# Rescheduling of the activation-table load and of the last query group's high/low split in the two attention blocks

A Trainium2 kernel in raw Bass, reviewed for correctness before it was run.

## The reference

~~~python
import numpy as np
import jax
import jax.numpy as jnp
def _softmax(x, axis=-1):
    return jax.nn.softmax(x, axis=axis)
def _gelu(x):
    return jax.nn.gelu(x, approximate=True)
def _silu(x):
    return jax.nn.silu(x)
def _sigmoid(x):
    return jax.nn.sigmoid(x)
def _layernorm(x, axis=-1, eps=1e-05):
    m = jnp.mean(x, axis=axis, keepdims=True)
    v = jnp.var(x, axis=axis, keepdims=True)
    return (x - m) / jnp.sqrt(v + eps)
def _scatter_add(tgt, idx, src, axis=0):
    return tgt.at[idx].add(src)
def _segment_sum(src, seg, n):
    return jax.ops.segment_sum(src, seg, n)
kernel_name = 'mk_xattn_ffn_d2_seqx_r8_cf6c20'
def setup_inputs(seed: int=0):
    np.random.seed(seed)
    _w = jnp.asarray
    def _rec_inputs():
        import jax
        import jax.numpy as jnp
        _rk = jax.random.key(seed)
        x = -0.0002928 + 1 * jax.random.normal(jax.random.fold_in(_rk, 1), (2, 512, 128), jnp.float32)
        _lenS = 512 - jax.random.randint(jax.random.fold_in(_rk, 7), (2,), 0, max(1, 512 // 4) + 1, jnp.int32)
        _lenS2 = 77 - jax.random.randint(jax.random.fold_in(_rk, 8), (2,), 0, max(1, 77 // 4) + 1, jnp.int32)
        _ctx_1024P = jax.random.normal(jax.random.fold_in(_rk, 11), (2, 16, 128), jnp.float32)
        _ctx_1024c = jax.random.dirichlet(jax.random.fold_in(_rk, 511), 0.3 * jnp.ones((16,), jnp.float32), (2, 77))
        _ctx_1024t = jnp.einsum('bsk,bkd->bsd', _ctx_1024c, _ctx_1024P)
        _ctx_1024t = _ctx_1024t * jax.lax.rsqrt(jnp.mean(jnp.square(_ctx_1024t)) + 1e-12) * 0.953939
        ctx_1024 = -1.39393e-06 + 0.999914 * (_ctx_1024t + 0.3 * jax.random.normal(jax.random.fold_in(_rk, 611), (2, 77, 128), jnp.float32))
        return (x, ctx_1024)
    x, ctx_1024 = _rec_inputs()
    def _L0_xattn_setup():
        import jax, jax.numpy as jnp
        import numpy as np
        D_MODEL = 128
        NUM_HEADS = 16
        HEAD_DIM = D_MODEL // NUM_HEADS
        SCALE = HEAD_DIM ** (-0.5)
        BIAS_LEN = 128
        ROPE_BASE = 10000.0
        LN_EPS = 1e-05
        def _layernorm(x, gamma, beta):
            mu = jnp.mean(x, axis=-1, keepdims=True)
            var = jnp.mean(jnp.square(x - mu), axis=-1, keepdims=True)
            return (x - mu) * jax.lax.rsqrt(var + LN_EPS) * gamma + beta
        def _rope(x, cos, sin):
            half = HEAD_DIM // 2
            c = cos[None, None, :, :]
            s = sin[None, None, :, :]
            x_even, x_odd = (x[..., :half], x[..., half:])
            return jnp.concatenate([x_even * c - x_odd * s, x_even * s + x_odd * c], axis=-1)
        def _temporal_bias(L_q, L_kv):
            pos = jnp.arange(BIAS_LEN, dtype=jnp.float32)
            dist = jnp.abs(pos[None, :] - pos[:, None])
            bias = jnp.exp(-dist * 0.1) - dist * 0.05
            if L_q <= BIAS_LEN and L_kv <= BIAS_LEN:
                return bias[:L_q, :L_kv]
            return jax.image.resize(bias, (L_q, L_kv), method='bilinear')
        key = jax.random.key(seed)
        ks = jax.random.split(key, 8)
        B, Lq, Lkv = (8, 64, 64)
        return {'decoder_hidden': jax.random.normal(ks[0], (B, Lq, D_MODEL), jnp.float32), 'encoder_output': jax.random.normal(ks[1], (B, Lkv, D_MODEL), jnp.float32), 'Wqkv': jax.random.normal(ks[2], (3 * D_MODEL, D_MODEL), jnp.float32) * 0.02, 'Wout': jax.random.normal(ks[3], (D_MODEL, D_MODEL), jnp.float32) * 0.02, 'b_out': jnp.zeros((D_MODEL,), jnp.float32), 'Wgate': jax.random.normal(ks[4], (D_MODEL, D_MODEL), jnp.float32) * 0.02, 'b_gate': jnp.zeros((D_MODEL,), jnp.float32), 'gamma': jnp.ones((D_MODEL,), jnp.float32), 'beta': jnp.zeros((D_MODEL,), jnp.float32)}
    _L0_xattn_all = _L0_xattn_setup()
    _L0_xattn_in = {k: v for k, v in _L0_xattn_all.items() if k in ('Wqkv', 'Wout', 'b_out', 'Wgate', 'b_gate', 'gamma', 'beta')}
    del _L0_xattn_all
    def _L0_ffn_setup():
        import jax, jax.numpy as jnp
        import numpy as np
        TOP_K = 2
        TEMP = 1.0
        key = jax.random.key(seed)
        ks = jax.random.split(key, 5)
        B, S, D, E = (4, 256, 128, 8)
        F = 4 * D
        x = jax.random.normal(ks[0], (B, S, D), dtype=jnp.float32)
        Wg = jax.random.normal(ks[1], (D, E), dtype=jnp.float32) * (1.0 / np.sqrt(D))
        bg = jnp.zeros((E,), dtype=jnp.float32)
        W1 = jax.random.normal(ks[2], (E, D, F), dtype=jnp.float32) * (1.0 / np.sqrt(D))
        b1 = jnp.zeros((E, F), dtype=jnp.float32)
        W2 = jax.random.normal(ks[3], (E, F, D), dtype=jnp.float32) * (1.0 / np.sqrt(F))
        b2 = jnp.zeros((E, D), dtype=jnp.float32)
        return {'x': x, 'Wg': Wg, 'bg': bg, 'W1': W1, 'b1': b1, 'W2': W2, 'b2': b2}
    _L0_ffn_all = _L0_ffn_setup()
    _L0_ffn_in = {k: v for k, v in _L0_ffn_all.items() if k in ('Wg', 'bg', 'W1', 'b1', 'W2', 'b2')}
    del _L0_ffn_all
    def _L1_xattn_setup():
        import jax, jax.numpy as jnp
        import numpy as np
        D_MODEL = 128
        N_HEADS = 16
        D_K = D_MODEL // N_HEADS
        key = jax.random.key(seed)
        ks = jax.random.split(key, 11)
        B, L, S = (2, 256, 256)
        scale = 1.0 / np.sqrt(D_MODEL)
        return {'x_q': jax.random.normal(ks[0], (B, L, D_MODEL), jnp.float32), 'x_k': jax.random.normal(ks[1], (B, S, D_MODEL), jnp.float32), 'x_v': jax.random.normal(ks[2], (B, S, D_MODEL), jnp.float32), 'W_Q': jax.random.normal(ks[3], (D_MODEL, D_MODEL), jnp.float32) * scale, 'b_Q': jax.random.normal(ks[4], (D_MODEL,), jnp.float32) * 0.01, 'W_K': jax.random.normal(ks[5], (D_MODEL, D_MODEL), jnp.float32) * scale, 'b_K': jax.random.normal(ks[6], (D_MODEL,), jnp.float32) * 0.01, 'W_V': jax.random.normal(ks[7], (D_MODEL, D_MODEL), jnp.float32) * scale, 'b_V': jax.random.normal(ks[8], (D_MODEL,), jnp.float32) * 0.01, 'W_O': jax.random.normal(ks[9], (D_MODEL, D_MODEL), jnp.float32) * scale, 'b_O': jax.random.normal(ks[10], (D_MODEL,), jnp.float32) * 0.01}
    _L1_xattn_all = _L1_xattn_setup()
    _L1_xattn_in = {k: v for k, v in _L1_xattn_all.items() if k in ('W_Q', 'b_Q', 'W_K', 'b_K', 'W_V', 'b_V', 'W_O', 'b_O')}
    del _L1_xattn_all
    def _L1_ffn_setup():
        import jax, jax.numpy as jnp
        import numpy as np
        NUM_EXPERTS = 8
        TOP_K = 2
        CAP_RATIO = 1.25
        INIT_STD = 0.02
        key = jax.random.key(seed)
        k1, k2, k3, k4 = jax.random.split(key, 4)
        B, T, H, F = (4, 256, 128, 512)
        x = jax.random.normal(k1, (B, T, H), jnp.float32)
        router_w = jax.random.normal(k2, (NUM_EXPERTS, H), jnp.float32) * INIT_STD
        w1 = jax.random.normal(k3, (NUM_EXPERTS, H, F), jnp.float32) * INIT_STD
        w2 = jax.random.normal(k4, (NUM_EXPERTS, F, H), jnp.float32) * INIT_STD
        return {'x': x, 'router_w': router_w, 'w1': w1, 'w2': w2}
    _L1_ffn_all = _L1_ffn_setup()
    _L1_ffn_in = {k: v for k, v in _L1_ffn_all.items() if k in ('router_w', 'w1', 'w2')}
    del _L1_ffn_all
    return {'x': x, 'ctx_1024': ctx_1024, 'L0_xattn_Wqkv': _L0_xattn_in['Wqkv'], 'L0_xattn_Wout': _L0_xattn_in['Wout'], 'L0_xattn_b_out': _L0_xattn_in['b_out'], 'L0_xattn_Wgate': _L0_xattn_in['Wgate'], 'L0_xattn_b_gate': _L0_xattn_in['b_gate'], 'L0_xattn_gamma': _L0_xattn_in['gamma'], 'L0_xattn_beta': _L0_xattn_in['beta'], 'L0_ffn_Wg': _L0_ffn_in['Wg'], 'L0_ffn_bg': _L0_ffn_in['bg'], 'L0_ffn_W1': _L0_ffn_in['W1'], 'L0_ffn_b1': _L0_ffn_in['b1'], 'L0_ffn_W2': _L0_ffn_in['W2'], 'L0_ffn_b2': _L0_ffn_in['b2'], 'L1_xattn_W_Q': _L1_xattn_in['W_Q'], 'L1_xattn_b_Q': _L1_xattn_in['b_Q'], 'L1_xattn_W_K': _L1_xattn_in['W_K'], 'L1_xattn_b_K': _L1_xattn_in['b_K'], 'L1_xattn_W_V': _L1_xattn_in['W_V'], 'L1_xattn_b_V': _L1_xattn_in['b_V'], 'L1_xattn_W_O': _L1_xattn_in['W_O'], 'L1_xattn_b_O': _L1_xattn_in['b_O'], 'L1_ffn_router_w': _L1_ffn_in['router_w'], 'L1_ffn_w1': _L1_ffn_in['w1'], 'L1_ffn_w2': _L1_ffn_in['w2']}
def reference(x, ctx_1024, L0_xattn_Wqkv, L0_xattn_Wout, L0_xattn_b_out, L0_xattn_Wgate, L0_xattn_b_gate, L0_xattn_gamma, L0_xattn_beta, L0_ffn_Wg, L0_ffn_bg, L0_ffn_W1, L0_ffn_b1, L0_ffn_W2, L0_ffn_b2, L1_xattn_W_Q, L1_xattn_b_Q, L1_xattn_W_K, L1_xattn_b_K, L1_xattn_W_V, L1_xattn_b_V, L1_xattn_W_O, L1_xattn_b_O, L1_ffn_router_w, L1_ffn_w1, L1_ffn_w2):
    import jax
    import jax.numpy as jnp
    def _L0_xattn_ref(decoder_hidden, encoder_output, Wqkv, Wout, b_out, Wgate, b_gate, gamma, beta):
        import jax, jax.numpy as jnp
        import numpy as np
        D_MODEL = 128
        NUM_HEADS = 16
        HEAD_DIM = D_MODEL // NUM_HEADS
        SCALE = HEAD_DIM ** (-0.5)
        BIAS_LEN = 128
        ROPE_BASE = 10000.0
        LN_EPS = 1e-05
        def _layernorm(x, gamma, beta):
            mu = jnp.mean(x, axis=-1, keepdims=True)
            var = jnp.mean(jnp.square(x - mu), axis=-1, keepdims=True)
            return (x - mu) * jax.lax.rsqrt(var + LN_EPS) * gamma + beta
        def _rope(x, cos, sin):
            half = HEAD_DIM // 2
            c = cos[None, None, :, :]
            s = sin[None, None, :, :]
            x_even, x_odd = (x[..., :half], x[..., half:])
            return jnp.concatenate([x_even * c - x_odd * s, x_even * s + x_odd * c], axis=-1)
        def _temporal_bias(L_q, L_kv):
            pos = jnp.arange(BIAS_LEN, dtype=jnp.float32)
            dist = jnp.abs(pos[None, :] - pos[:, None])
            bias = jnp.exp(-dist * 0.1) - dist * 0.05
            if L_q <= BIAS_LEN and L_kv <= BIAS_LEN:
                return bias[:L_q, :L_kv]
            return jax.image.resize(bias, (L_q, L_kv), method='bilinear')
        B, L_q, _ = decoder_hidden.shape
        L_kv = encoder_output.shape[1]
        residual = decoder_hidden
        q_in = _layernorm(decoder_hidden, gamma, beta)
        kv_in = _layernorm(encoder_output, gamma, beta)
        q = q_in @ Wqkv[:D_MODEL].T
        k = kv_in @ Wqkv[D_MODEL:2 * D_MODEL].T
        v = kv_in @ Wqkv[2 * D_MODEL:].T
        q = q.reshape(B, L_q, NUM_HEADS, HEAD_DIM).transpose(0, 2, 1, 3)
        k = k.reshape(B, L_kv, NUM_HEADS, HEAD_DIM).transpose(0, 2, 1, 3)
        v = v.reshape(B, L_kv, NUM_HEADS, HEAD_DIM).transpose(0, 2, 1, 3)
        L = max(L_q, L_kv)
        inv_freq = 1.0 / ROPE_BASE ** (jnp.arange(0, HEAD_DIM, 2, dtype=jnp.float32) / HEAD_DIM)
        freqs = jnp.arange(L, dtype=jnp.float32)[:, None] * inv_freq[None, :]
        cos, sin = (jnp.cos(freqs), jnp.sin(freqs))
        q = _rope(q, cos[:L_q], sin[:L_q])
        k = _rope(k, cos[:L_kv], sin[:L_kv])
        scores = jnp.einsum('bhqd,bhkd->bhqk', q, k) * SCALE
        scores = scores + _temporal_bias(L_q, L_kv)[None, None, :, :]
        attn = jax.nn.softmax(scores, axis=-1)
        attended = jnp.einsum('bhqk,bhkd->bhqd', attn, v)
        attended = attended.transpose(0, 2, 1, 3).reshape(B, L_q, D_MODEL)
        attended = attended @ Wout.T + b_out
        gate = jax.nn.sigmoid(attended @ Wgate.T + b_gate)
        output = gate * attended + (1.0 - gate) * residual
        return output
    def _L0_ffn_ref(x, Wg, bg, W1, b1, W2, b2):
        import jax, jax.numpy as jnp
        import numpy as np
        TOP_K = 2
        TEMP = 1.0
        gates = (jnp.einsum('bsd,de->bse', x, Wg) + bg) / (TEMP + 1e-06)
        weights, indices = jax.lax.top_k(gates, TOP_K)
        weights = jax.nn.softmax(weights, axis=-1)
        h = jax.nn.silu(jnp.einsum('bsd,edf->bsef', x, W1) + b1)
        all_out = jnp.einsum('bsef,efd->bsed', h, W2) + b2
        gathered = jnp.take_along_axis(all_out, indices[..., None], axis=2)
        out = jnp.sum(gathered * weights[..., None], axis=2)
        return out
    def _L1_xattn_ref(x_q, x_k, x_v, W_Q, b_Q, W_K, b_K, W_V, b_V, W_O, b_O):
        import jax, jax.numpy as jnp
        import numpy as np
        D_MODEL = 128
        N_HEADS = 16
        D_K = D_MODEL // N_HEADS
        B, L, _ = x_q.shape
        S = x_k.shape[1]
        H, dk = (N_HEADS, D_K)
        Q = (x_q @ W_Q + b_Q).reshape(B, L, H, dk).transpose(0, 2, 1, 3)
        K = (x_k @ W_K + b_K).reshape(B, S, H, dk).transpose(0, 2, 1, 3)
        V = (x_v @ W_V + b_V).reshape(B, S, H, dk).transpose(0, 2, 1, 3)
        scores = jnp.einsum('bhld,bhsd->bhls', Q, K) / jnp.sqrt(jnp.float32(dk))
        attn = jax.nn.softmax(scores, axis=-1)
        ctx = jnp.einsum('bhls,bhsd->bhld', attn, V)
        ctx = ctx.transpose(0, 2, 1, 3).reshape(B, L, H * dk)
        out = ctx @ W_O + b_O
        return out
    def _L1_ffn_ref(x, router_w, w1, w2):
        import jax, jax.numpy as jnp
        import numpy as np
        NUM_EXPERTS = 8
        TOP_K = 2
        CAP_RATIO = 1.25
        INIT_STD = 0.02
        B, T, H = x.shape
        E, K = (NUM_EXPERTS, TOP_K)
        xf = x.reshape(-1, H)
        N = xf.shape[0]
        P = N * K
        capacity = int(CAP_RATio * N * K / E) + 1 if False else int(CAP_RATIO * N * K / E) + 1
        logits = xf @ router_w.T
        probs = jax.nn.softmax(logits, axis=-1)
        k_probs, k_idx = jax.lax.top_k(probs, K)
        k_probs = k_probs / jnp.sum(k_probs, axis=-1, keepdims=True)
        flat_e = k_idx.reshape(-1)
        onehot = jax.nn.one_hot(flat_e, E, dtype=jnp.int32)
        rank = jnp.take_along_axis(jnp.cumsum(onehot, axis=0) - 1, flat_e[:, None], axis=1)[:, 0]
        keep = rank < capacity
        slot = jnp.minimum(rank, capacity - 1)
        token_id = jnp.arange(P) // K
        dispatched = jnp.where(keep[:, None], xf[token_id], 0.0)
        buf = jnp.zeros((E, capacity, H), x.dtype).at[flat_e, slot].add(dispatched)
        h = jax.nn.silu(jnp.einsum('ech,ehf->ecf', buf, w1))
        out_buf = jnp.einsum('ecf,efh->ech', h, w2)
        pair_out = out_buf[flat_e, slot] * keep[:, None].astype(x.dtype)
        combined = jnp.sum(pair_out.reshape(N, K, H) * k_probs[..., None], axis=1)
        return combined.reshape(B, T, H) + x
    x = x + _L0_xattn_ref(_layernorm(x, axis=-1), ctx_1024, L0_xattn_Wqkv, L0_xattn_Wout, L0_xattn_b_out, L0_xattn_Wgate, L0_xattn_b_gate, L0_xattn_gamma, L0_xattn_beta)
    x = x + _L0_ffn_ref(_layernorm(x, axis=-1), L0_ffn_Wg, L0_ffn_bg, L0_ffn_W1, L0_ffn_b1, L0_ffn_W2, L0_ffn_b2)
    x = x + _L1_xattn_ref(_layernorm(x, axis=-1), ctx_1024, ctx_1024, L1_xattn_W_Q, L1_xattn_b_Q, L1_xattn_W_K, L1_xattn_b_K, L1_xattn_W_V, L1_xattn_b_V, L1_xattn_W_O, L1_xattn_b_O)
    x = x + _L1_ffn_ref(_layernorm(x, axis=-1), L1_ffn_router_w, L1_ffn_w1, L1_ffn_w2)
    return x
_drawn_inputs = setup_inputs
def setup_inputs(seed=0):
    import zlib
    import numpy as np
    out = dict(_drawn_inputs(seed))
    spreads = {'L0_xattn_b_out': (0.0, 0.1),
     'L0_xattn_b_gate': (0.0, 0.1),
     'L0_xattn_gamma': (1.0, 0.6),
     'L0_xattn_beta': (0.0, 0.8),
     'L0_ffn_bg': (0.0, 0.1),
     'L0_ffn_b1': (0.0, 0.285),
     'L0_ffn_b2': (0.0, 0.1)}
    factors = {'L0_xattn_Wqkv': 2.816,
     'L0_xattn_Wout': 3.465,
     'L0_xattn_Wgate': 4.768,
     'L1_xattn_b_Q': 8.0,
     'L1_xattn_b_K': 8.0,
     'L1_xattn_b_V': 8.0,
     'L1_xattn_b_O': 8.0,
     'L1_ffn_router_w': 4.7,
     'L1_ffn_w1': 4.174,
     'L1_ffn_w2': 4.169}
    for name, (base, spread) in spreads.items():
        noise = np.random.default_rng([zlib.crc32(name.encode()), seed]).standard_normal(out[name].shape)
        drawn = base * np.exp(spread * noise) if base else spread * noise
        out[name] = jnp.asarray(drawn.astype(out[name].dtype))
    for name, factor in factors.items():
        out[name] = (out[name] * factor).astype(out[name].dtype)
    return out
~~~

## The kernel before

This version passed the check below.

Parts that the change does not touch are left out, as marked.

~~~python
import numpy as np
import concourse.bass as bass
from concourse import mybir
from contextlib import ExitStack
B, T, D = 2, 512, 128
KV = 77
H, DH = 16, 8
P = 128
TILES = B * T // P
TB = T // P
KP = KV + 1
Q4 = 4
BN = 128
NEAR = P * BN // T + 2
LOW = 64
ST = 3 * H // Q4 * DH
GT = 2
GROUPS = TILES // GT
GQ = GT * P
UG = H // Q4
UNITS = UG * GROUPS
AHEAD = 2
RING = 4
E, K2 = 8, 2
FF = 512
FC = FF // P
SLOT = 384
SC = SLOT // P
PIECE = 2
PIECES = E // PIECE
RAWS = 3
NSLOT = E * SLOT
NPAIR = B * T * K2
ROW = D + 1
CAP_D = int(1.25 * B * T * K2 / E) + 1
EPS = 1e-5
SCALE = DH ** -0.5
GATE_DIV = float(np.float32(1.0) / np.float32(1.0 + 1e-6))
WARM_START = 13
WARM_SUM = 12
WARM_TAIL = [0, 2]
WARM_ROWS = [3, 3]
C_COS, C_SIN, C_MASK = 0, T, 2 * T
C_IOTA = C_MASK + Q4
C_PAIR = C_IOTA + E
C_BROW = C_PAIR + TILES * K2
C_BCOL = C_BROW + TB * KP
C_END = C_BCOL + TB * P
R_BOUT, R_BGATE, R_BO, R_BV, R_BG, R_B2 = 0, D, 2 * D, 3 * D, 4 * D, 4 * D + E
R_END = R_B2 + E * D
V_GAMMA, V_BETA, V_BOUT, V_BQ, V_BK, V_B1 = 0, 1, 2, 3, 4, 5
V_END = V_B1 + E * FC
W_FIRST = 5
W_NAMES = ["q0", "q0p", "k0", "k0p", "v0", "out0", "gate0", "q1", "k1", "v1", "o1"]
PE_STEPS = [dict(gate3=5, project=4, gate=7, turn=9, logits=10, ranks=11, next_context=8, next_parts=10,
                 next_keys=11, turn3=7, logits3=9, ranks3=10),
            dict(project=4, turn=7, logits=7, ranks=9)]
DVE_STEPS = [dict(attended=5, projected3=6, residual3=7, hidden3=9, projected=8, residual=9, hidden=10,
                  choose=12, slots=13, next_context=11, next_parts=13, next_keys=14, choose3=11, slots3=12),
             dict(attended=5, residual=7, hidden=8, choose=10, slots=11)]
ACT_STEPS = [dict(projected3=4, tanh3=5, projected=5, tanh=7, copies=8, turned=9),
             dict(copies=9, turned=7)]
POOL_STEPS = [dict(deviation=10, residual=12, send=15),
              dict(deviation=5, residual=7, send=10)]
PE_QUERIES = [[(-1, "tokens", 0), (-1, "queries", 0), (-1, "keys", 0), (-1, "tokens", 1), (-1, "tokens", 2),
               (-1, "queries", 1), (-1, "stack", 0), (-1, "queries", 2), (-1, "tokens", 3), (-1, "stack", 1),
               (0, "queries", 3), (1, "stack", 2), (3, "stack", 3)],
              [(-1, "tokens", 0), (-1, "queries", 0), (-1, "tokens", 1), (-1, "tokens", 2), (-1, "queries", 1),
               (-1, "stack", 0), (-1, "tokens", 3), (-1, "queries", 2), (-1, "stack", 1), (0, "queries", 3),
               (1, "stack", 2), (3, "stack", 3)]]
ACT_QUERIES = [[(-1, "tokens", 0), (-1, "keys", 0), (-1, "tokens", 1), (-1, "high", 0), (-1, "tokens", 2),
                (-1, "high", 1), (-1, "stack", 0), (-1, "tokens", 3), (-1, "high", 2), (-1, "stack", 1),
                (0, "high", 3), (1, "stack", 2), (2, "stack", 3)],
               [(-1, "tokens", 0), (-1, "keys", 0), (-1, "high", 0), (-1, "tokens", 1), (-1, "high", 1),
                (-1, "tokens", 2), (-1, "stack", 0), (-1, "tokens", 3), (-1, "high", 2), (-1, "stack", 1),
                (0, "high", 3), (1, "stack", 2), (2, "stack", 3)]]
DVE_QUERIES = [[(-1, "rotated", 0), (-1, "keys", 0), (-1, "rotated", 1), (-1, "stack", 0), (-1, "rotated", 2),
                (-1, "bias", 0), (-1, "stack", 1), (0, "rotated", 3), (1, "stack", 2), (2, "stack", 3),
                (3, "keys", 1)],
               [(-1, "sum", 0), (-1, "sum", 1), (-1, "norm", 0), (-1, "sum", 2), (-1, "norm", 1),
                (-1, "sum", 3), (-1, "norm", 2), (-1, "norm", 3), (-1, "low", 0), (-1, "low", 1),
                (-1, "stack", 0), (-1, "low", 2), (-1, "stack", 1), (0, "low", 3), (1, "stack", 2),
                (2, "stack", 3)]]
WEIGHT_TURNS = [[6, 7, 8, 9], [3, 4, 5, 6]]
def at_turn(queries, turn):
    return [(name, g) for when, name, g in queries if when == turn]
def due(steps, u):
    for name, delay in steps.items():
        g, rest = divmod(u - delay - (UG - 1), UG)
        if name[-1] == "3":
            if u == UNITS - 1 + delay:
                yield name[:-1], GROUPS - 1
        elif rest == 0 and 0 <= g < GROUPS and not (g == GROUPS - 1 and name + "3" in steps):
            yield name, g
def bias_factors():
    pos = np.arange(BN, dtype=np.float64)
    dist = np.abs(pos[None, :] - pos[:, None])
    bias = np.exp(-dist * 0.1) - dist * 0.05
    def weights(out):
        inv = BN / out
        at = (np.arange(out) + 0.5) * inv - 0.5
        w = np.maximum(0.0, 1.0 - np.abs(at[None, :] - np.arange(BN)[:, None]) / max(inv, 1.0))
        return w / w.sum(axis=0, keepdims=True)
    over_keys = bias @ weights(KV)
    over_tokens = weights(T)
    for t in range(TB):
        first = min(max(t * P * BN // T - 1, 0), BN - NEAR)
        yield over_keys[first:first + NEAR], over_tokens[first:first + NEAR, t * P:(t + 1) * P]
def constants():
    c = np.zeros((P, C_END), np.float32)
    half = DH // 2
    inv_freq = 1.0 / 10000.0 ** (np.arange(0, DH, 2, dtype=np.float32) / np.float32(DH))
    freqs = np.arange(T, dtype=np.float32)[:, None] * inv_freq.astype(np.float32)[None, :]
    lane = np.arange(P) % DH
    angle = freqs[:, lane % half].T.astype(np.float32)
    c[:, C_COS:C_COS + T] = np.cos(angle.astype(np.float64))
    c[:, C_SIN:C_SIN + T] = np.where(lane[:, None] < half, -1.0, 1.0) * np.sin(angle.astype(np.float64))
    for t, (by_key, by_token) in enumerate(bias_factors()):
        for first in (0, LOW):
            c[first:first + NEAR, C_BROW + t * KP:C_BROW + t * KP + KV] = by_key
            c[first:first + NEAR, C_BCOL + t * P:C_BCOL + (t + 1) * P] = by_token
    part = np.arange(P)[:, None]
    own = np.where(part < ST, part // DH % Q4, part - ST)
    c[:, C_MASK:C_MASK + Q4] = own == np.arange(Q4)[None, :]
    c[:, C_IOTA:C_IOTA + E] = np.arange(E)[None, :]
    token = np.arange(TILES)[None, :, None] * P + np.arange(P)[:, None, None]
    c[:, C_PAIR:C_PAIR + TILES * K2] = (token * K2 + np.arange(K2)).reshape(P, TILES * K2)
    return c
def two_block_kernel(nc, x, ctx, consts, sq, cols, rows, wg, wr, w1b, w2b, w1d, w2d, out):
    F32, BF16, U32 = mybir.dt.float32, mybir.dt.bfloat16, mybir.dt.uint32
    F32R = mybir.dt.float32r
    ALU = mybir.AluOpType
    ACT = mybir.ActivationFunctionType
    AX = mybir.AxisListType
    with ExitStack() as stack:
        def sb(name, shape, dt=F32):
            return stack.enter_context(nc.sbuf_tensor(name, shape, dt))
        def sem(name):
            return stack.enter_context(nc.semaphore(name))
        sent = [nc.dram_tensor(f"sent{m}", (NSLOT, ROW), F32, kind="Internal").ap() for m in range(2)]
        back = [nc.dram_tensor(f"back{m}", (NPAIR, D), F32, kind="Internal").ap() for m in range(2)]
        cst = sb("cst", [P, C_END])
        sqw = sb("sqw", [P, len(W_NAMES), D])
        col = sb("col", [P, V_END])
        row = sb("row", [P, R_END])
        router = sb("router", [P, 2, E])
        w1hi = sb("w1hi", [P, E, FF], F32R)
        w1lo = sb("w1lo", [P, E, FF], F32R)
        w2 = sb("w2", [P, E, FC, D])
        blank = sb("blank", [P, SC, ROW])
        identr = sb("identr", [P, P], F32R)
        ident = identr[:].bitcast(F32)
        tri = sb("tri", [P, P], BF16)
        ones = sb("ones", [P, P], BF16)
        power = sb("power", [P, TILES])
        hidk = sb("hidk", [P, TILES, K2, ROW])
        hidb = sb("hidb", [P, TILES, D])
        pairu = sb("pairu", [P, E, SC], U32)
        xres = sb("xres", [P, TILES, D])
        hid = sb("hid", [P, TILES, D])
        base = sb("base", [P, TILES, D])
        norm = sb("norm", [P, TILES, D])
        ctxs = sb("ctxs", [KV, B, D])
        ctxn = sb("ctxn", [KV, B, D])
        stats = sb("stats", [P, TILES, 6])
        mv = sb("mv", [P, TILES, 2])
        vare = sb("vare", [P, TILES])
        rstd = sb("rstd", [P, TILES])
        inT = sb("inT", [P, B, T])
        kinT = sb("kinT", [P, B, KV])
        q32 = sb("q32", [P, 2, GQ])
        ropeb = sb("ropeb", [P, 2, GQ])
        qhi = sb("qhi", [P, 2, GQ], F32R)
        qlo = sb("qlo", [P, 2, GQ], F32R)
        sel = sb("sel", [P, 2, UG, ST], F32R)
        kT = sb("kT", [P, B, KP])
        ropek = sb("ropek", [P, B, KV])
        khi = sb("khi", [P, B, KP], F32R)
        klo = sb("klo", [P, B, KP], F32R)
        krep = sb("krep", [ST, UG, B * KP])
        qst = sb("qst", [P, UG, B * T], F32R)
        kst = sb("kst", [P, B, H, KP], F32R)
        vpad = sb("vpad", [KV, B, H, 32])
        onepad = sb("onepad", [KV, 4, 32])
        peak = sb("peak", [P, 2, GT, Q4], F32R)
        probT = sb("probT", [P, RING, Q4, GQ])
        bkey = sb("bkey", [P, TB, KP], F32R)
        btok = sb("btok", [P, TB, P], F32R)
        spare = sb("spare", [1, 4])
        one = sb("one", [1, P])
        attT = sb("attT", [P, B, T])
        numden = cst[:, 0:2 * GQ].rearrange("p (i t) -> p i t", i=2)
        rden = cst[:, 2 * GQ:3 * GQ]
        yT = cst[:, 3 * GQ:4 * GQ]
        ytok = hidb
        gbias = sb("gbias", [P, E])
        logit = sb("logit", [P, TILES, E])
        top = sb("top", [P, TILES, 8])
        topi = sb("topi", [P, TILES, 8], U32)
        topf = sb("topf", [P, TILES, K2])
        pick = sb("pick", [P, TILES, K2, E])
        picked = sb("picked", [P, TILES, E], BF16)
        ranked = sb("ranked", [P, TILES, K2, E])
        rank = sb("rank", [P, TILES, K2])
        slot = sb("slot", [P, TILES, K2])
        over = sb("over", [P, TILES, K2])
        slotu = sb("slotu", [P, TILES, K2], U32)
        wdif = sb("wdif", [P, TILES])
        wexp = sb("wexp", [P, TILES])
        wden = sb("wden", [P, TILES])
        wtok = sb("wtok", [P, TILES, K2])
        xe = sb("xe", [P, E, SC, ROW])
        xhi = sb("xhi", [P, 2, SLOT], F32R)
        xlo = sb("xlo", [P, 2, SLOT], F32R)
        hT = sb("hT", [P, 2, FC, SLOT])
        ye = probT[:].rearrange("p g h q -> p (g h q)")[:, 0:E * SC * D].rearrange("p (e c d) -> p e c d", e=E, c=SC)
        got = xe[:].rearrange("p e c d -> p (e c d)")[:, 0:TILES * K2 * D]\
            .rearrange("p (t k d) -> p t k d", t=TILES, k=K2)
        raw = hT[:].rearrange("p a f s -> p (a f s)").rearrange("p (n e f) -> p n e f", e=PIECE, f=FF)
        most = sb("most", [P, 1])
        mostu = sb("mostu", [P, 1], U32)
        wover = sb("wover", [P, TILES, E])
        overh = hT[:].rearrange("p a f s -> p (a f s)")[:, 0:FC * T].rearrange("p (f t) -> p f t", f=FC)
        ps = stack.enter_context(nc.psum_tensor("ps", [P, 8, 512], F32))
        BS, BK, BND, BMX, BY, BR = 0, 2, 4, 5, 6, 7
        STACK_BANKS = [BS, BK, BY, BY]
        def tokens_bank(g):
            return (BR, BND)[g % 2]
        def queries_bank(g):
            return (BY, BMX, BY, BND)[g]
        def weight(name):
            return sqw[:, W_NAMES.index(name), :]
        s_ctx = sem("ctx_loaded")
        s_x = [sem(f"x_loaded{b}") for b in range(B)]
        s_sq = sem("square_weights_loaded")
        s_cst = sem("constants_loaded")
        s_cstb = sem("bias_factors_loaded")
# ... lines 238 to 319 left out
        CAP = [SLOT, CAP_D]
        EVEN = [c + c % 2 for c in CAP]
# ... lines 322 to 329 left out
        def overflows(eng):
            eng.wait_ge(s_most, 1)
            return eng.If(eng.value_load(mostu[0:1, 0:1], min_val=0, max_val=B * T) > SLOT)
        block = stack.enter_context(nc.Block())
        @block.sync
        def _(sp):
# ... lines 336 to 467 left out
                    for c in range(SC):
                        n = chunk_rows(CAP[m], c)
                        pool.indirect_dma_start(
                            back[m], bass.IndirectOffsetOnAxis(ap=pairu[0:n, e, c:c + 1], axis=0),
                            ye[0:n, e, c, :], None, bounds_check=NPAIR - 1, oob_is_err=False).then_inc(s_back[m], 16)
            def rotary_sum(g):
                pool.wait_ge(s_rope, g + 1)
                q = q32[:, g % 2, :]
                pool.tensor_tensor(q, q, ropeb[:, g % 2, :], ALU.add).then_inc(s_qsum, 1)
            def low_queries(g):
                pool.wait_ge(s_qhi, g + 1)
                if g >= 2:
                    pool.wait_ge(s_qrep, g - 1)
                pool.tensor_tensor(qlo[:, g % 2, :], q32[:, g % 2, :], qhi[:, g % 2, :].bitcast(F32), ALU.subtract)\
                    .then_inc(s_qlo, 1)
            deviations(slice(0, B), KV)
            for b in range(B):
                deviations(of_batch(b))
            pool.affine_select(out=tri[:], in_=tri[:], compare_op=ALU.is_gt, fill=0.0, base=0,
                               pattern=[[1, P]], channel_multiplier=-1).then_inc(s_set, 1)
            for j in range(4):
                pool.memset(onepad[:, j, DH * j:DH * j + DH], 1.0).then_inc(s_set, 1)
            pool.wait_ge(s_set, 3)
            blocks = ident.rearrange("p (j c) -> p j c", j=UG)
            n = ST // 3
            pool.tensor_copy(sel[:, 0, :, 0:n], blocks).then_inc(s_set, 1)
            pool.tensor_copy(sel[:, 1, :, n:2 * n], blocks).then_inc(s_set, 1)
            pool.tensor_copy(sel[:, 0, :, 2 * n:3 * n], blocks).then_inc(s_set, 1)
            for b in range(B):
                deviations(of_batch(b))
            for g in range(GROUPS):
                rotary_sum(g)
                low_queries(g)
            pool.wait_ge(s_rows, 64)
            pool.wait_ge(s_cst, 32)
            for b in range(B):
                s = of_batch(b)
                pool.tensor_tensor(base[:, s, :], xres[:, s, :], hid[:, s, :], ALU.add).then_inc(s_hbase, 1)
                pool.tensor_tensor(hidb[:, s, :], hid[:, s, :],
                                   row[:, R_BOUT:R_BOUT + D].unsqueeze(1).broadcast_to([P, TB, D]),
                                   ALU.subtract).then_inc(s_hbase, 1)
            pool.tensor_copy(hidk[:, :, :, D], cst[:, C_PAIR:C_PAIR + TILES * K2].rearrange("p (t k) -> p t k", k=K2))\
                .then_inc(s_pool, 1)
            step[0] += 1
            pool.wait_ge(s_pool, step[0])
            route(0)
            give_back(0)
            for g in range(GROUPS):
                deviations(of_group(g))
            route(1)
            give_back(1)
        @block.scalar
        def _(act):
            act.dma_start(col[:], cols).then_inc(s_cst, 16)
            act.dma_start(cst[:, 0:C_BROW], consts[:, 0:C_BROW]).then_inc(s_cst, 16)
            act.dma_start(cst[:, C_BROW:C_END], consts[:, C_BROW:C_END]).then_inc(s_cstb, 16)
            act.wait_ge(s_cst, 32)
            for b in range(B):
                own = cst[ST:ST + Q4, C_MASK:C_MASK + Q4].unsqueeze(1).unsqueeze(3).broadcast_to([Q4, UG, Q4, KP])
                act.activation(kst[ST:ST + Q4, b].rearrange("p (j q) k -> p j q k", j=UG), own, ACT.Identity)\
                   .then_inc(s_kones, 1)
            def high_weights(m, k):
                act.wait_ge(s_w1[k], 16 * (m + 1))
                act.copy(w1hi[:, PIECE * k:PIECE * k + PIECE, :], raw[:, k % RAWS]).then_inc(s_w1hi[m], 1)
            def load_table(func, n):
                act.activation(spare[0:1, n:n + 1], one[0:1, 0:1], func)
            def maxima(a, u):
                b, at, j = place(u)
                act.wait_ge(s_pkT[a], u + 1)
                act.copy(qst[ST:ST + Q4, j, at:at + GQ], ps[0:Q4, BMX, GQ * (u % 2):GQ * (u % 2) + GQ])\
                   .then_inc(s_pkTsb[a], 1)
            def attention(a, u):
                if u == 0:
                    maxima(a, 0)
                g, rest = divmod(u - AHEAD - 1, UG)
                if rest == UG - 1 and 0 <= g < GROUPS:
                    act.wait_ge(s_pv[a], UG * (g + 1))
                    if g >= 1:
                        act.wait_ge(s_att[a], g)
                    act.copy(numden, ps[:, BND, :].rearrange("p (i t) -> p i t", i=2)).then_inc(s_nd[a], 1)
                if u < UNITS:
                    act.wait_ge(s_st[a], u + 1)
                    if u >= RING:
                        act.wait_ge(s_pv[a], u - RING + 1)
                    act.activation(probT[0:KV, u % RING].rearrange("p (i q) t -> p i (q t)", i=2),
                                   ps[0:KV, BK:BK + 2, :], ACT.Exp).then_inc(s_exp[a], 1)
                if u + 1 < UNITS:
                    maxima(a, u + 1)
            def tanh(a, g):
                act.wait_ge(s_z, g + 1)
                act.activation(norm[:, GT * g:GT * g + GT, :], ps[:, BY, 0:GQ].rearrange("p (t d) -> p t d", t=GT),
                               ACT.Tanh, scale=0.5).then_inc(s_tanh, 1)
            def projected(a, g):
                act.wait_ge(s_yz, g + 1)
                act.activation(yT, ps[:, BY, 0:GQ], ACT.Identity, bias=col[:, V_BOUT:V_BOUT + 1]).then_inc(s_yT, 1)
            def copies(m, g):
                act.wait_ge(s_hid[m], g + 1)
                s = slice(GT * g, GT * g + GT)
                act.copy(hidk[:, s, 1, 0:D], hidk[:, s, 0, 0:D]).then_inc(s_hidk[m], 1)
            def turned(m, g):
                act.wait_ge(s_hTp[m], g + 1)
                b, at = divmod(g, GROUPS // B)
                act.copy(inT[:, b, GQ * at:GQ * at + GQ], ps[:, BR, 0:GQ]).then_inc(s_hTsb[m], 1)
            def weights(m):
                act.wait_ge(s_dif[m], GROUPS)
                act.activation(wexp[:], wdif[:], ACT.Exp).then_inc(s_wexp[m], 1)
            steps = dict(projected=projected, tanh=tanh, copies=copies, turned=turned)
            def experts(m):
                act.wait_ge(s_w1lo[m], PIECES)
                for e in range(E):
                    for f in range(FC):
                        n = FC * e + f
                        act.wait_ge(s_up[m], n + 1)
                        if e >= 2:
                            act.wait_ge(s_down[m], e - 1)
                        bias = col[:, V_B1 + n:V_B1 + n + 1] if m == 0 else 0.0
                        act.activation(hT[:, e % 2, f, 0:CAP[m]], ps[:, 2 + n % 4, 0:CAP[m]], ACT.Silu,
                                       bias=bias).then_inc(s_silu[m], 1)
            def keys_out(a):
                act.wait_ge(s_krep, a + 1)
                rep = ps[0:ST, BND:BND + 2, :].rearrange("p i (j c) -> p (i j) c", j=2)
                act.copy(krep[:], rep[:, :, 0:B * KP]).then_inc(s_krepsb, 1)
            def attention_input(a, g):
                act.wait_ge(s_inTp, GROUPS * a + g + 1)
                b, at = divmod(g, GROUPS // B)
                dst = inT[:, b, GQ * at:GQ * at + GQ]
                if a == 0:
                    act.activation(dst, ps[:, tokens_bank(g), 0:GQ], ACT.Identity, scale=col[:, V_GAMMA:V_GAMMA + 1],
                                   bias=col[:, V_BETA:V_BETA + 1]).then_inc(s_inT, 1)
                else:
                    act.copy(dst, ps[:, tokens_bank(g), 0:GQ]).then_inc(s_inT, 1)
            def high_queries(a, g):
                if g >= 2:
                    act.wait_ge(s_qrep, GROUPS * a + g - 1)
                if a == 0:
                    act.wait_ge(s_qsum, g + 1)
                    act.copy(qhi[:, g % 2, :], q32[:, g % 2, :]).then_inc(s_qhi, 1)
                else:
                    act.wait_ge(s_q, GROUPS + g + 1)
                    act.activation(qhi[:, g % 2, :], ps[:, queries_bank(g), 0:GQ], ACT.Identity,
                                   bias=col[:, V_BQ:V_BQ + 1]).then_inc(s_qhi, 1)
            def stack_half(a, g):
                act.wait_ge(s_qrep, GROUPS * a + g + 1)
                act.copy(*stacked(g, 0)).then_inc(s_qstA, 1)
            def query_steps(a, turn):
                for name, g in at_turn(ACT_QUERIES[a], turn):
                    if name == "tokens":
                        attention_input(a, g)
                    elif name == "high":
                        high_queries(a, g)
                    elif name == "stack":
                        stack_half(a, g)
                    elif a == 0:
                        keys_out(0)
            for a in range(2):
                query_steps(a, -1)
                load_table(ACT.Exp, 2 + a)
                for u in range(UNITS + max(ACT_STEPS[a].values())):
                    query_steps(a, u)
                    attention(a, u)
                    if u in WEIGHT_TURNS[a]:
                        high_weights(a, WEIGHT_TURNS[a].index(u))
                    for name, g in due(ACT_STEPS[a], u):
                        steps[name](a, g)
                if a == 0:
                    keys_out(1)
                weights(a)
                load_table(ACT.Silu, a)
                experts(a)
                if a == 0:
                    with overflows(act):
                        for e in range(E):
                            for b in range(B):
                                n = B * e + b
                                for f in range(FC):
                                    act.wait_ge(s_oup, FC * n + f + 1)
                                    if f == 0 and n >= 1:
                                        act.wait_ge(s_odown, n)
                                    act.activation(overh[:, f, :], ps[:, f, :], ACT.Silu,
                                                   bias=col[:, V_B1 + FC * e + f:V_B1 + FC * e + f + 1])\
                                       .then_inc(s_osilu, 1)
        @block.vector
        def _(dve):
            order = {s_dve: 0, s_oorder: 0}
            def link(ins, on=s_dve):
                order[on] += 1
                ins.then_inc(on, 1)
                dve.wait_ge(on, order[on])
            def variances(src, n, at, parts=P):
                for k in range(n):
                    last = dve.bn_stats(stats[0:parts, at + k, :], src[:, k, :])
                link(last)
                for k in range(n):
                    last = dve.bn_aggr(mv[0:parts, at + k, :], stats[0:parts, at + k, :])
                last.then_inc(s_var, 1)
            group = [0]
            def normed(dst, src, n, at, parts=P):
                group[0] += 1
                dve.wait_ge(s_rstd, group[0])
                for k in range(n):
                    last = dve.tensor_scalar(dst[:, k, :], src[:, k, :], mv[0:parts, at + k, 0:1],
                                             rstd[0:parts, at + k:at + k + 1], ALU.subtract, ALU.mult)
                return last
            def attention(a, u):
                if u < UNITS:
                    dve.wait_ge(s_sc[a], u + 1)
                    s = ps[:, BS:BS + 2, 0:Q4 * KP].rearrange("p i (q k) -> p i q k", q=Q4)[:, :, :, 0:KV]
                    dve.tensor_reduce(peak[:, u % 2], s, AX.X, ALU.max, negate=True).then_inc(s_peak[a], 1)
            def rows_of(g):
                return slice(GT * g, GT * g + GT)
            def attended(a, g):
                dve.wait_ge(s_nd[a], g + 1)
                b, at = divmod(g, GROUPS // B)
                link(dve.reciprocal(rden, numden[:, 1]))
                dve.tensor_tensor(attT[:, b, GQ * at:GQ * at + GQ], numden[:, 0], rden, ALU.mult)\
                   .then_inc(s_att[a], 1)
            def projected(a, g):
                dve.wait_ge(s_yz, g + 1)
                dve.wait_ge(s_yT, g + 1)
                if g == 0:
                    dve.wait_ge(s_hbase, 2 * B)
                dve.tensor_tensor(ytok[:, rows_of(g), :], ps[:, BY, GQ:2 * GQ].rearrange("p (t d) -> p t d", t=GT),
                                  hidb[:, rows_of(g), :], ALU.subtract).then_inc(s_yread, 1)
            def residual(a, g):
                s = rows_of(g)
                if a == 0:
                    dve.wait_ge(s_tanh, g + 1)
                    dve.wait_ge(s_yread, g + 1)
                    link(dve.scalar_tensor_tensor(out=ytok[:, s, :], in0=norm[:, s, :], scalar=1.0, in1=ytok[:, s, :],
                                                  op0=ALU.add, op1=ALU.mult))
                    link(dve.scalar_tensor_tensor(out=xres[:, s, :], in0=ytok[:, s, :], scalar=0.5, in1=base[:, s, :],
                                                  op0=ALU.mult, op1=ALU.add))
                else:
                    dve.wait_ge(s_yz, GROUPS + g + 1)
                    bo = row[:, R_BO:R_BO + D].unsqueeze(1).broadcast_to([P, GT, D])
                    dve.tensor_tensor(ytok[:, s, :], ps[:, BY, 0:GQ].rearrange("p (t d) -> p t d", t=GT), bo, ALU.add)\
                       .then_inc(s_yread, 1)
                    dve.wait_ge(s_yread, GROUPS + g + 1)
                    link(dve.tensor_tensor(xres[:, s, :], xres[:, s, :], ytok[:, s, :], ALU.add))
                variances(xres[:, s, :], GT, GT * g)
            def hidden(m, g):
                if m == 1 and g == 0:
                    dve.wait_ge(s_sent[0], 16 * NPAIR // P)
                normed(hidk[:, rows_of(g), 0, 0:D], xres[:, rows_of(g), :], GT, GT * g).then_inc(s_hid[m], 1)
            def choose(m, g):
                s = rows_of(g)
                dve.wait_ge(s_log[m], g + 1)
                lp = ps[:, BR, 0:GT * E].rearrange("p (t e) -> p t e", t=GT)
                if m == 0:
                    bg = gbias[:].unsqueeze(1).broadcast_to([P, GT, E])
                    link(dve.scalar_tensor_tensor(out=logit[:, s, :], in0=lp, scalar=GATE_DIV, in1=bg,
                                                  op0=ALU.mult, op1=ALU.add))
                else:
                    link(dve.tensor_copy(logit[:, s, :], lp))
                for t in range(GT * g, GT * g + GT):
                    last = dve.max(top[:, t, :], logit[:, t, :])
                link(last)
                for t in range(GT * g, GT * g + GT):
                    last = dve.max_index(topi[:, t, :], top[:, t, :], logit[:, t, :])
                order[s_dve] += 1
                last.then_inc(s_dve, 1)
                dve.tensor_tensor(wdif[:, s], top[:, s, 1], top[:, s, 0], ALU.subtract).then_inc(s_dif[m], 1)
                dve.wait_ge(s_dve, order[s_dve])
                link(dve.tensor_copy(topf[:, s, :], topi[:, s, 0:K2]))
                iota = cst[:, C_IOTA:C_IOTA + E].unsqueeze(1).unsqueeze(1).broadcast_to([P, GT, K2, E])
                link(dve.tensor_tensor(pick[:, s], topf[:, s, :].unsqueeze(3).broadcast_to([P, GT, K2, E]), iota,
                                       ALU.is_equal))
                dve.tensor_tensor(picked[:, s, :], pick[:, s, 0, :], pick[:, s, 1, :], ALU.add).then_inc(s_pick[m], 1)
            def slots(m, g):
                s = rows_of(g)
                dve.wait_ge(s_rank[m], g + 1)
                rp = ps[:, BR, P:P + GT * E].rearrange("p (t e) -> p t e", t=GT)
                link(dve.tensor_tensor(ranked[:, s], pick[:, s], rp.unsqueeze(2).broadcast_to([P, GT, K2, E]), ALU.mult))
                link(dve.tensor_reduce(rank[:, s, :], ranked[:, s], AX.X, ALU.add))
                dve.tensor_scalar(over[:, s, :], rank[:, s, :], float(CAP[m]), float(NSLOT), ALU.is_ge, ALU.mult)
                link(dve.scalar_tensor_tensor(out=slot[:, s, :], in0=topf[:, s, :], scalar=float(SLOT),
                                              in1=rank[:, s, :], op0=ALU.mult, op1=ALU.add))
                dve.tensor_tensor(slotu[:, s, :], slot[:, s, :], over[:, s, :], ALU.add).then_inc(s_slot[m], 1)
                if m == 0 and g == GROUPS - 1:
                    link(dve.tensor_reduce(most[:], ps[:, BR, 2 * P:2 * P + E], AX.X, ALU.max))
                    dve.tensor_copy(mostu[:], most[:]).then_inc(s_most, 1)
            def keys_and_values(a):
                dve.wait_ge(s_kv, a + 1)
                kp = ps[:, 2, 0:B * KV].rearrange("p (b k) -> p b k", b=B)
                k = kT[:, :, 0:KV]
                if a == 0:
                    kr = ps[:, 2, 256:256 + B * KV].rearrange("p (b k) -> p b k", b=B)
                    cos = cst[:, C_COS:C_COS + KV].unsqueeze(1).broadcast_to([P, B, KV])
                    sin = cst[:, C_SIN:C_SIN + KV].unsqueeze(1).broadcast_to([P, B, KV])
                    link(dve.memset(kT[:, :, KV:KP], 0.0))
                    link(dve.scalar_tensor_tensor(out=k, in0=kp, scalar=SCALE, in1=cos, op0=ALU.mult, op1=ALU.mult))
                    link(dve.scalar_tensor_tensor(out=ropek[:], in0=kr, scalar=SCALE, in1=sin, op0=ALU.mult, op1=ALU.mult))
                    link(dve.tensor_tensor(k, k, ropek[:], ALU.add))
                else:
                    link(dve.tensor_scalar(k, kp, col[:, V_BK:V_BK + 1], SCALE, ALU.add, ALU.mult))
                link(dve.tensor_copy(khi[:], kT[:]))
                dve.tensor_tensor(klo[:], kT[:], khi[:].bitcast(F32), ALU.subtract).then_inc(s_ksplit, 1)
                if a == 0:
                    dve.wait_ge(s_iset, 6)
                for b in range(B):
                    v = ps[0:KV, 3, b * D:(b + 1) * D].rearrange("p (g j d) -> p g j d", g=4, j=4)
                    for j in range(4):
                        dst = vpad[:, b, j:H:4, DH * j:DH * j + DH]
                        if a == 0:
                            last = dve.tensor_copy(dst, v[:, :, j, :])
                        else:
                            bv = row[0:KV, R_BV:R_BV + D].rearrange("p (g j d) -> p g j d", g=4, j=4)
                            last = dve.tensor_tensor(dst, v[:, :, j, :], bv[:, :, j, :], ALU.add)
                last.then_inc(s_kvfree, 1)
            def stack_keys(a, b):
                dve.wait_ge(s_krepsb, a + 1)
                own = cst[0:ST, C_MASK:C_MASK + Q4].unsqueeze(1).unsqueeze(3).broadcast_to([ST, UG, Q4, KP])
# ... lines 780 to 897 left out
            def query_steps(a, turn):
                for name, g in at_turn(DVE_QUERIES[a], turn):
# ... lines 900 to 903 left out
                    elif name == "rotated":
                        queries(g)
                    elif name == "low":
                        low_queries(g)
                    elif name == "stack":
                        stack_half(a, g)
                    elif name == "keys":
# ... lines 911 to 1246 left out
def kernel(x, ctx_1024, L0_xattn_Wqkv, L0_xattn_Wout, L0_xattn_b_out, L0_xattn_Wgate, L0_xattn_b_gate,
# ... lines 1248 to 1275 left out
    args = [nc.dram_tensor(k, v.shape, mybir.dt.from_np(v.dtype), kind="ExternalInput").ap() for k, v in arrays.items()]
    out = nc.dram_tensor("out", (B, T, D), mybir.dt.float32, kind="ExternalOutput").ap()
# ... lines 1278 to 1281 left out
~~~

## The change

The change trims stalls around the start of each attention block. The dummy activation that brings in the Exp table is issued before the query preparation instead of after it, so that its cost hides under the wait for the first transposed tokens. In the second block, the high and low halves of query group 3 move from turn 0 to turn 1 on the Scalar and Vector engines, so that the first softmax units start sooner. The arithmetic is unchanged.

~~~diff
--- before.py
+++ after.py
@@ -72,15 +72,15 @@
                 (-1, "high", 1), (-1, "stack", 0), (-1, "tokens", 3), (-1, "high", 2), (-1, "stack", 1),
                 (0, "high", 3), (1, "stack", 2), (2, "stack", 3)],
                [(-1, "tokens", 0), (-1, "keys", 0), (-1, "high", 0), (-1, "tokens", 1), (-1, "high", 1),
                 (-1, "tokens", 2), (-1, "stack", 0), (-1, "tokens", 3), (-1, "high", 2), (-1, "stack", 1),
-                (0, "high", 3), (1, "stack", 2), (2, "stack", 3)]]
+                (1, "high", 3), (1, "stack", 2), (2, "stack", 3)]]
 DVE_QUERIES = [[(-1, "rotated", 0), (-1, "keys", 0), (-1, "rotated", 1), (-1, "stack", 0), (-1, "rotated", 2),
                 (-1, "bias", 0), (-1, "stack", 1), (0, "rotated", 3), (1, "stack", 2), (2, "stack", 3),
                 (3, "keys", 1)],
                [(-1, "sum", 0), (-1, "sum", 1), (-1, "norm", 0), (-1, "sum", 2), (-1, "norm", 1),
                 (-1, "sum", 3), (-1, "norm", 2), (-1, "norm", 3), (-1, "low", 0), (-1, "low", 1),
-                (-1, "stack", 0), (-1, "low", 2), (-1, "stack", 1), (0, "low", 3), (1, "stack", 2),
+                (-1, "stack", 0), (-1, "low", 2), (-1, "stack", 1), (1, "low", 3), (1, "stack", 2),
                 (2, "stack", 3)]]
 WEIGHT_TURNS = [[6, 7, 8, 9], [3, 4, 5, 6]]
 def at_turn(queries, turn):
     return [(name, g) for when, name, g in queries if when == turn]
@@ -619,10 +619,10 @@
                         stack_half(a, g)
                     elif a == 0:
                         keys_out(0)
             for a in range(2):
+                load_table(ACT.Exp, 2 + a)
                 query_steps(a, -1)
-                load_table(ACT.Exp, 2 + a)
                 for u in range(UNITS + max(ACT_STEPS[a].values())):
                     query_steps(a, u)
                     attention(a, u)
                     if u in WEIGHT_TURNS[a]:
~~~

## The check

The check is the build for the chip, then a run in the instruction-level simulator with its race detector on. The run must end, and the outputs must be finite and agree with the reference within bounds. The ways it can end:

A. it passes
B. a data race: two accesses to the same memory (SBUF, PSUM or DRAM) that nothing orders, a PSUM bank conflict among them
C. a semaphore race: a wait that different increments can meet, or an increment or clear that is not ordered with a wait and can change what the wait sees
D. deadlock or hang: instructions wait on each other for ever, whether the build finds the cycle, the simulator stops, or the run times out
E. NaN or inf turns up in an output or on the way
F. wrong values: finite, but they differ from the reference by more than the check allows
G. a read of memory that was never written or still holds another tile's data, or an access out of bounds
H. the build refuses the kernel: no space, an operand or instruction that the hardware rules do not allow, or a check of the builder such as low-precision accumulation
I. the chip stops the program with an error

## The review, before the run

**1. The operand of the early table load (least trusted).**
`load_table` runs `act.activation(spare[0:1, n:n + 1], one[0:1, 0:1], func)`, so it reads `one`. The Scalar block is shown whole and never writes `one`. Another engine must fill it, in a part left out.

- Before the change, block 0 reached this read after `query_steps(0, -1)`. Its first step is `act.wait_ge(s_inTp, GROUPS * a + g + 1)`. That wait chains through the tensor engine's transposes to the norm and the identity, so early memsets on Vector or GPSIMD were very likely ordered too.
- After the change, the only Scalar wait ahead of the read is `act.wait_ge(s_cst, 32)`. Those 32 counts come from Scalar's own two DMAs, of `cols` and `consts`. No other engine's progress is implied.
- The `kst` activations in between wait on nothing else.

The DMAs take microseconds, so a memset has probably landed and the value is probably 1.0. A likely delay is not an ordering. The Trainium skill's "Architecture — The Big Picture" says engines run in parallel and synchronize only through semaphores. A detector that follows happens-before should report the write of `one` against this read. The read is safe only if `one` is filled before the Block and something orders that fill.

In block 1 the same move is safe, because Scalar has long since waited on everything.

**2. Wait cycle in block 1, turn 1.**
Vector's low 3 presumably waits for Scalar's high 3 through `s_qhi`. High 3 now comes after Scalar's turn 0, which ends with `maxima(a, 1)`. That waits `s_pkT[1] >= 2`, which needs Vector's peak 1.

- If Vector ran `query_steps(a, 1)` before `attention(a, 1)`, low 3 would block peak 1 and all would stop.
- The Vector loop is left out, but the passing schedule constrains it. Tensor's `project=4` falls on turn 7 and needs Vector's `attended=5` on turn 8. Likewise `turn` on 12 needs `hidden` on 13.
- If Vector's due steps follow its attention, scores must run one unit ahead. Vector's stack 3 on turn 2 against Tensor's stack 3 on turn 3 then likely points to peak before query steps. In that order low 3 follows peak 1 and there is no cycle.
- Another consistent order puts both query and due steps before attention, and it would deadlock. It is less natural.

**3. Bank BND.**
`queries_bank(3)` is bank 4, which also collects the first attention product. If that product is issued on Tensor turn 2, its wait on `s_exp` for unit 0 no longer covers high 3, since exp 0 now precedes it. Ordering must come from Tensor's turn-2 dependence on peak 2 or on maxima 2, both after the reads, or from an explicit wait. A product issued ahead of those waits would race.

**4. Checked and found safe.**
- Increment counts: one `s_qhi` per group remains in the order 0, 1, 2, 3; the number of low steps is unchanged.
- High 3's waits, `s_qrep >= GROUPS + 2` and `s_q >= GROUPS + 4`, are met by stack 1 at turn -1 and queries 3 at turn 0.
- `qhi`/`qlo` slot 1: high 3 still waits for stack 1 before reusing it.
- Tensor's stack 3 at turn 3 still follows the split, now in turn 1. Group 3 is first needed by unit 12.
- Within turn 1, high 3 precedes stack 2 on Scalar and low 3 precedes it on Vector. Stack 2 needs neither, so this only delays it.
- `spare` columns: Exp uses 2 and 3, Silu uses 0 and 1, with no overlap.
- Activation tables: query steps use only Identity and copy. The skill's "ScalarE: Activation LUTs" says cheap functions such as these appear in every set, so an early Exp load is not displaced.
- Shapes, dtypes, allocation and numerics do not change.

Chances: A 0.27, B 0.50, C 0.01, D 0.16, E 0.01, F 0.01, G 0.03, H 0.005, I 0.005.

Forecast: B

## The result

The version failed with a data race.

~~~text
RaceCondition: Single-core race (core 0)
READ(one) without proper synchronization with prior op WRITE(one) which is Pool instruction #11, but this READ is only synchronized with Pool instructions through #4.
Prior Instruction I-172 :  PL Memset out=[dt.float32@one_set:[[128, 1], [1, 128]]] mode=Const constant=1065353216  update:S[ident_steps]++1
Current Instruction I-647 : ACT Activation out=[dt.float32@spare_set+2:[[4, 1], [1, 1]]] in=[dt.float32@one_set:[[128, 1], [1, 1]], 0, 1, 0] func=ActivationFunctionType.Exp 
~~~

## The repair

A later version passed the same check. Against the failing version:

~~~diff
--- before.py
+++ after.py
@@ -614,20 +614,23 @@
                     if name == "tokens":
                         attention_input(a, g)
                     elif name == "high":
                         high_queries(a, g)
                     elif name == "stack":
                         stack_half(a, g)
                     elif a == 0:
                         keys_out(0)
             for a in range(2):
-                load_table(ACT.Exp, 2 + a)
+                if a == 1:
+                    load_table(ACT.Exp, 3)
                 query_steps(a, -1)
+                if a == 0:
+                    load_table(ACT.Exp, 2)
                 for u in range(UNITS + max(ACT_STEPS[a].values())):
                     query_steps(a, u)
                     attention(a, u)
                     if u in WEIGHT_TURNS[a]:
                         high_weights(a, WEIGHT_TURNS[a].index(u))
                     for name, g in due(ACT_STEPS[a], u):
                         steps[name](a, g)
                 if a == 0:
                     keys_out(1)
~~~

## Why

The fault is the new position of one call. In `for a in range(2):` the line `load_table(ACT.Exp, 2 + a)` now stands before `query_steps(a, -1)`. Its body, `act.activation(spare[0:1, n:n + 1], one[0:1, 0:1], func)`, reads `one`.

The message identifies the trip. The output is `spare_set+2`, which is column 2 of `spare`. `2 + a` is 2 only at a = 0, and the Silu calls use columns 0 and 1. So the read is block 0's Exp load. The other access is a Pool memset of `one` over 1 row of 128 elements. Its constant 1065353216 is the bit pattern of float32 1.0.

In Scalar's printed block, what precedes that read is three DMA starts, `act.wait_ge(s_cst, 32)` and the `kst` activations. The first two DMAs are what Scalar itself adds to `s_cst`, 16 each. None of these lines waits for the memset. The detector finds Scalar ordered only after Pool instruction #4, while the memset is #11. Scalar's Exp load can therefore run before the memset has landed.

In the old order, `query_steps(0, -1)` came first. Its "high" step for group 0 runs `act.wait_ge(s_qsum, g + 1)`. `s_qsum` is raised on Pool by `rotary_sum`, after the setup work there. The first "tokens" step also waits on `s_inTp`. Either may have carried the order. The earlier version passed, so something in that sequence did.

The repair puts the a = 0 load back after `query_steps`, through `if a == 0:` and `load_table(ACT.Exp, 2)`. This restores the order and is a cure, although an indirect one. No shown line waits on the memset's own semaphore for this purpose, so the load still leans on waits placed for other data. A wait on that semaphore just before the early load, for a count that cannot be reached before the memset completes, should also serve (not run).

The lines `if a == 1:` and `load_table(ACT.Exp, 3)` keep the early load in block 1, where Scalar has already passed block 0's waits. They remove nothing. Moving "high" 3 and "low" 3 to turn 1 is unrelated, because the repaired version keeps both moves and passes.

The evidence does not settle three things: where the memset stands in the code, what orders Scalar after Pool #4, and which wait in block 0 first covers #11.

## On a chip

The race is real on a chip too: the Trainium skill's "Architecture — The Big Picture" says engines synchronize only through semaphores, so the read may see old bytes of `one`. Harm to the outputs looks unlikely, since the result goes to `spare`, which no printed line reads, and the call exists to bring in the table. That rests on the printed code only; no chip run is shown.

## The review in hindsight

The review was right. The deciding step was to list what Scalar had waited on before the moved read: "After the change, the only Scalar wait ahead of the read is `act.wait_ge(s_cst, 32)`". It then declined to take a likely delay for an ordering, and it correctly cleared block 1.

Two statements need a qualification. "No other engine's progress is implied" holds for the `s_cst` wait as far as the printed code shows, but not for everything ahead of the read, because the detector credits Scalar with Pool instructions through #4. For the old order the review relied on `s_inTp` and a guessed chain to the norm and the identity. A printed link to Pool was closer: `high_queries` waits on `s_qsum`, which Pool's `rotary_sum` raises, and group 0's "high" step lies in turn -1.

The worries over a wait cycle in turn 1 and over bank BND were left open. The repaired version keeps both schedule moves and passes, so neither one occurs under this check.

## What to carry to other kernels

When an instruction is moved earlier on its engine, list every operand it reads, dummy operands included, and find the wait that now stands between each writer and the read. An operand set once by another engine may have been ordered only by waits meant for other data, and hoisting past those waits removes the order. In a loop, check the first trip separately, because later trips inherit waits that it has not yet passed.
